# A change to a kernel

A Trainium2 kernel in raw Bass. Each change is traced through the code before it is run; then its result is given, and at the end why.

## The inputs

From the reference program:

~~~python
kernel_name = 'mk_recurrent_d1_jaxref_r4_818ee7'
_drawn_inputs = setup_inputs
def setup_inputs(seed: int=0):
    np.random.seed(seed)
    _w = jnp.asarray
    def _L0_attn_setup():
        import jax, jax.numpy as jnp
        import numpy as np
        THETA_BASE = 10000.0
        def _rope_tables(head_dim, seq_len):
            inv_freq = 1.0 / THETA_BASE ** (jnp.arange(0, head_dim, 2, dtype=jnp.float32) / head_dim)
            pos = jnp.arange(seq_len, dtype=jnp.float32)
            angles = pos[:, None] * inv_freq[None, :]
            angles = jnp.concatenate([angles, angles], axis=1)
            return (jnp.cos(angles), jnp.sin(angles))
        def _apply_rope(x, cos, sin):
            hd = x.shape[-1]
            x1, x2 = (x[..., :hd // 2], x[..., hd // 2:])
            rotated = jnp.concatenate([-x2, x1], axis=-1)
            return x * cos + rotated * sin
        key = jax.random.key(seed)
        ks = jax.random.split(key, 5)
        b, s, d = (2, 512, 256)
        x = jax.random.normal(ks[0], (b, s, d), dtype=jnp.float32)
        scale = 1.0 / np.sqrt(d)
        W_q = jax.random.normal(ks[1], (d, d), dtype=jnp.float32) * scale
        W_k = jax.random.normal(ks[2], (d, d), dtype=jnp.float32) * scale
        W_v = jax.random.normal(ks[3], (d, d), dtype=jnp.float32) * scale
        W_o = jax.random.normal(ks[4], (d, d), dtype=jnp.float32) * scale
        return {'x': x, 'W_q': W_q, 'W_k': W_k, 'W_v': W_v, 'W_o': W_o}
    _L0_attn_in = _L0_attn_setup()
    def _L0_ffn_setup():
        import jax, jax.numpy as jnp
        import numpy as np
        DIM = 256
        MLP_MULT = 4
        NUM_EXPERTS = 8
        EXPERT_HIDDEN = MLP_MULT * DIM // NUM_EXPERTS
        key = jax.random.key(seed)
        k_x, k_r, k_fc, k_pj = jax.random.split(key, 4)
        x = jax.random.normal(k_x, (4, 1024, DIM), dtype=jnp.float32)
        w_router = jax.random.normal(k_r, (NUM_EXPERTS, DIM), dtype=jnp.float32) * (1.0 / np.sqrt(DIM))
        w_fc = jax.random.normal(k_fc, (NUM_EXPERTS, EXPERT_HIDDEN, DIM), dtype=jnp.float32) * (1.0 / np.sqrt(DIM))
        w_proj = jax.random.normal(k_pj, (NUM_EXPERTS, DIM, EXPERT_HIDDEN), dtype=jnp.float32) * (1.0 / np.sqrt(EXPERT_HIDDEN))
        return {'x': x, 'w_router': w_router, 'w_fc': w_fc, 'w_proj': w_proj}
    _L0_ffn_in = _L0_ffn_setup()
    _d = {'L0_attn_x': _L0_attn_in['x'], 'L0_attn_W_q': _L0_attn_in['W_q'], 'L0_attn_W_k': _L0_attn_in['W_k'], 'L0_attn_W_v': _L0_attn_in['W_v'], 'L0_attn_W_o': _L0_attn_in['W_o'], 'L0_ffn_w_router': _L0_ffn_in['w_router'], 'L0_ffn_w_fc': _L0_ffn_in['w_fc'], 'L0_ffn_w_proj': _L0_ffn_in['w_proj']}
    _x0 = _d['L0_attn_x']
    _d['L0_attn_x'] = jax.random.normal(jax.random.fold_in(jax.random.key(seed), 1), (16, 1024, 256), dtype=_x0.dtype)
    del _x0
    return _d
def setup_inputs(seed=0):
    import zlib
    import numpy as np
    out = dict(_drawn_inputs(seed))
    spreads = {}
    factors = {}
    for name, (base, spread) in spreads.items():
        noise = np.random.default_rng([zlib.crc32(name.encode()), seed]).standard_normal(out[name].shape)
        drawn = base * np.exp(spread * noise) if base else spread * noise
        out[name] = jnp.asarray(drawn.astype(out[name].dtype))
    for name, factor in factors.items():
        out[name] = (out[name] * factor).astype(out[name].dtype)
    return out
~~~

## The kernel

This version passes the check below. Parts that the changes do not touch are left out, as marked.

~~~python
from contextlib import ExitStack
import numpy as np
import concourse.bass as bass
from concourse import mybir
F32 = mybir.dt.float32
BF16 = mybir.dt.bfloat16
F32R = mybir.dt.float32r
U32 = mybir.dt.uint32
ALU = mybir.AluOpType
ACT = mybir.ActivationFunctionType
P = 128
B, S, D = 16, 1024, 256
H, HD = 16, 16
E, HID = 8, 128
EPS = 1e-5
GH = 4
NG = H // GH
GW = GH * HD
TOK = 512
SUB = TOK // P
NT = B * S // TOK
TPB = S // TOK
DC = D // P
PARTS = 3
SLOT_Q = (0, 0, 0, 1, 1, 2)
SLOT_K = (0, 1, 2, 0, 1, 0)
KS = len(SLOT_Q) * HD
VW = 2 * HD
VP = HD + 1
V_ROW = GH * VP
LOWEST = -3.0e38
NB = S // P
NS = NT * SUB
V_COLS = NB * V_ROW + VW - VP
KM = KS + PARTS
LOADS = 2 * len(SLOT_Q) + 1
LOAD = 16 * LOADS
BLK = 256
NBLK = B * S // BLK + E
def routing_tables(nc, ctx):
    slot = ctx.enter_context(nc.sbuf_tensor("slot", [P, NS], U32))
    block_expert = ctx.enter_context(nc.sbuf_tensor("block_expert", [P, NBLK], U32))
    return slot, block_expert
XS = 8
def expert_operands(nc, ctx):
    xs_sb = ctx.enter_context(nc.sbuf_tensor("xs_sb", [P, XS, BLK // P, D], F32))
    w_all = ctx.enter_context(nc.sbuf_tensor("w_all", [P, E, DC * HID + D], F32))
    xs_loaded = [ctx.enter_context(nc.semaphore(f"xs_loaded{r}")) for r in range(XS)]
    weights_loaded = ctx.enter_context(nc.semaphore("weights_loaded"))
# ... lines 50 to 52 left out
def constants(nc, ctx):
    ident_f = ctx.enter_context(nc.sbuf_tensor("ident_f", [P, P], F32))
    ident_b = ctx.enter_context(nc.sbuf_tensor("ident_b", [P, P], BF16))
    mask = ctx.enter_context(nc.sbuf_tensor("mask", [P, S], F32))
    return ident_f, ident_b, mask
def first_operands(nc, ctx):
    q = ctx.enter_context(nc.sbuf_tensor("q_st0", [KM, S // 512, GH * 512], BF16))
    k = ctx.enter_context(nc.sbuf_tensor("k_st0", [KM, S // 512, GH * 512], BF16))
# ... lines 61 to 66 stand in the diff
        dst, part = (q, k)[a], (SLOT_Q, SLOT_K)[a][slot]
        src = parts_dram[:, a, part].rearrange("(b c) (d g h) t -> b g d c (h t)", c=TPB, g=NG, h=GH)[b, r]
        sp.dma_start(dst[slot:KS:len(SLOT_Q)], src).then_inc(loaded, 16)
# ... lines 70 to 83 stand in the diff
    w_all_raw = sb("w_all_raw", [P, DC, NQKV])
    w_all_hl = [sb(f"w_all_{n}", [P, DC, NQKV], F32R) for n in ("hi", "lo")]
    rope_sb = sb("rope_sb", [P, 2, S])
# ... lines 87 to 95 left out
    xT_hl = [sb(f"xT_{n}", [P, 2, DC, TOK], F32R) for n in ("hi", "lo")]
    rope_s = sb("rope_s", [P, 2, 2, TOK])
    roped = sb("roped", [P, 2, 2, TOK])
# ... lines 99 to 130 stand in the diff
    w_hi_cut = sem("w_hi_cut")
    w_lo_cut = sem("w_lo_cut")
    consts_zeroed = sem("consts_zeroed")
    consts_ready = sem("consts_ready")
# ... lines 135 to 143 left out
    logits_ready = sem("logits_ready")
    v_ready = sem("v_ready")
    qk_ready = sem("qk_ready")
    qk_used = sem("qk_used")
    product = sem("product")
    part1_done = sem("part1_done")
    rest_ready = sem("rest_ready")
    part2_done = sem("part2_done")
    part3_done = sem("part3_done")
# ... lines 153 to 162 stand in the diff
        return [w[:, c, a * D:(a + 1) * D].rearrange("p (d g h) -> p g d h", g=NG, h=GH) for w in w_all_hl]
    IDENT, ONES, CONSTS = 1, 4, 9
    CUTS = 2 * DC + 1
    FIRST_GROUP_AT = 10
    NM = 2 * NT
    block = ctx.enter_context(nc.Block())
    @block.sync
    def _(sp):
        def load_x(t):
            sp.dma_start(x_sb[:, t % XR], x[t].rearrange("(s p) d -> p s d", p=P)).then_inc(x_loaded[t % XR], 16)
        def store_xn(t):
            sp.dma_start(xn_dram[t], xn[:, t % 2].rearrange("p s d -> p (s d)")).then_inc(xn_stored[t % 2], 16)
# ... lines 175 to 181 left out
        sp.dma_start(w_all_raw[:], w_all.rearrange("(c p) n -> p c n", p=P)).then_inc(w_loaded, 16)
        load_x(1)
        sp.dma_start(rope_sb[:], rope).then_inc(tables_loaded, 16)
        sp.dma_start(ids_sb[:], expert_ids).then_inc(tables_loaded, 16)
# ... lines 186 to 343 left out
    def _(dve):
# ... lines 345 to 376 left out
        def rotate(m):
            t, a = divmod(m, 2)
            u, at = m % 2, (t % TPB) * TOK
            cos, sin = (rope_sb[:, i, at:at + TOK] for i in range(2))
            first, second = ps_qk[2 * u], ps_qk[2 * u + 1]
# ... lines 382 to 386 left out
            times(rope_s[:, u, 1], first, sin).then_inc(product, 1)
            times(first[:], first, cos).then_inc(product, 1)
# ... lines 389 to 391 left out
            if m >= 2:
                dve.wait_ge(rest_ready, m - 1)
            dve.wait_ge(product, 4 * m + 3)
# ... lines 395 to 415 stand in the diff
                ln_stats(t + 2)
                ln_aggregate(t + 2)
# ... lines 418 to 463 stand in the diff
            if t > 0:
                pe.wait_ge(xT_lo_ready, DC * t)
            for s in subs:
                pe.wait_ge(xn_ready, SUB * t + s + 1)
                for c in range(DC):
                    mm = nc.tensor.transpose(ps_f[c][:, s * P:(s + 1) * P], xn[:, t % 2, s, c * P:(c + 1) * P],
                                             ident[:])
                mm.then_inc(f_ready, 1)
        PASSES = [(c, i, j) for c in range(DC) for i, j in ((0, 0), (0, 1), (1, 0))]
        def three_passes(out, lhs, rhs):
            for c, i, j in PASSES:
                mm = nc.tensor.matmul(out, lhs(i, c), rhs(j, c), start=((c, i, j) == PASSES[0]),
                                      stop=((c, i, j) == PASSES[-1]))
            return mm
        def values(n):
            t, s = divmod(n, SUB)
            if n >= 2:
                pe.wait_ge(v_ready, n - 1)
            three_passes(ps_vr[n % 2][:, 0:D + E], lambda i, c: xT_hl[i][:, t % 2, c, s * P:(s + 1) * P],
                         lambda j, c: w_all_hl[j][:, c, 2 * D:NQKV]).then_inc(vr_ready, 1)
        def heads(m, k):
            t, a = divmod(m, 2)
            cols = slice((2 * a + k) * P, (2 * a + k + 1) * P)
            if m >= 2:
                pe.wait_ge(qk_used, 2 * (m - 2) + k + 1)
            three_passes(ps_qk[2 * (m % 2) + k][:], lambda i, c: w_all_hl[i][:, c, cols],
                         lambda j, c: xT_hl[j][:, t % 2, c, :]).then_inc(qk_ready, 1)
        pe.wait_ge(consts_ready, IDENT)
        transpose_xn(0, range(SUB))
        pe.wait_ge(w_lo_cut, CUTS)
        for m in range(NM):
            t, a = divmod(m, 2)
            pe.wait_ge(xT_lo_ready, DC * (t + 1))
            values(2 * m)
            if a == 1 and t + 1 < NT:
                transpose_xn(t + 1, (2, 3))
            heads(m, 0)
            values(2 * m + 1)
# ... lines 502 to 523 stand in the diff
        return ctx.enter_context(nc.psum_tensor(name, [P, width], F32))
# ... lines 525 to 540 stand in the diff
    PB = 4
    probs = sb("probs", [P, PB, GH, 512])
# ... lines 543 to 548 stand in the diff
    ps_cols = [bank(f"ps_cols{i}") for i in range(CB)]
    ps_ctx = bank("ps_ctx")
# ... lines 551 to 557 stand in the diff
    cols_ready = sem("cols_ready")
    exp_done = sem("exp_done")
    masked = sem("masked")
    pv_done = sem("pv_done")
    ctx_copied = sem("ctx_copied")
    ctx_stored = [sem(f"ctx_stored{c}") for c in range(HALVES)]
# ... lines 564 to 567 left out
    STEPS = []
    for c in range(HALVES):
        for j in range(IB * (c + 1)):
            q0 = max(P * j, 512 * c)
            STEPS.append((c, j, q0, 512 * (c + 1) - q0, len([s for s in STEPS if s[5]]), q0 == P * j))
    NS = len(STEPS)
    HALF_END = [IB, NS]
    N_DIAG = NB
    ITEMS = [(2, 3), (0, 0), (1, 2), (0, 2), (1, 3), (1, 0), (3, 1), (3, 3),
# ... lines 577 to 579 left out
    NI = len(ITEMS)
    MAX_OPS = 4
    HALF_ITEMS = NI // 2
# ... lines 583 to 596 left out
    def events():
        rows, maxima = iter(range(NI)), iter((1, 0))
        steps = iter(range(-1, NS - 1))
        names = {"R": ("row", rows), "M": ("max", maxima), "V": ("values", steps)}
# ... lines 601 to 630 stand in the diff
    def small_bank(i):
# ... lines 632 to 638 stand in the diff
            body(n, n % RING, n == 0, n == N - 1)
    block = ctx.enter_context(nc.Block())
    CLEARS = NBLK * BLK // (4 * P)
    CLEAR_GROUPS = 9
    CLEARED = CLEARS // CLEAR_GROUPS
    def subs_scattered(n):
        at = [NT * SUB * max(m - CLEAR_GROUPS, 0) // (N - CLEAR_GROUPS) for m in (n, n + 1)]
        return range(*at)
# ... lines 647 to 649 left out
    def _(sp):
# ... lines 651 to 653 left out
        def load_max(n, r, c):
            sp.wait_ge(max_moved, 2 * n + c + 1)
            sp.dma_start(q_st[r][KS:KM, c, :], max_T[:, c, :]).then_inc(max_loaded[c], 16)
        def store_ctx(n, b, r, c):
            sp.wait_ge(ctx_copied, 2 * n + c + 1)
            sp.dma_start(ctx_dram[b * TPB + c, r], ctx_raw[:, c]).then_inc(ctx_stored[c], 16)
        def load_xn(t):
            sp.dma_start(xn_sb[:, t % 2].rearrange("p s d -> p (s d)"), xn_dram[t]).then_inc(xn_loaded[t % 2], 16)
# ... lines 662 to 670 left out
        def group(n, b, r, first, last):
# ... lines 672 to 693 left out
            if n == EXPERT_WEIGHTS_AT:
                for d in range(DC):
                    sp.dma_start(w_all[:, :, d * HID:(d + 1) * HID],
                                 w_fc[d * P:(d + 1) * P].rearrange("p (e h) -> p e h", e=E)).then_inc(weights_loaded, 16)
                sp.dma_start(w_all[:, :, DC * HID:], w_proj).then_inc(weights_loaded, 16)
            if last:
                for u in range(2):
                    sp.wait_ge(scattered[u], 16 * NT * SUB // 2)
# ... lines 702 to 712 left out
    def _(pool):
        for r in range(RING):
            nc.gpsimd.memset(k_st[r][KS:KM], 1.0).then_inc(ones_set, 1)
        pool.wait_ge(ones_set, RING)
        for r in range(1, RING):
            nc.gpsimd.memset(v_st[r][:, NB * V_ROW:], 0.0).then_inc(ones_set, 1)
        pool.wait_ge(ones_set, 2 * RING - 1)
        nc.gpsimd.memset(zeros[:], 0.0).then_inc(zeros_set, 1)
# ... lines 721 to 726 stand in the diff
                pool.indirect_dma_start(out=xs_dram[:, :],
                                        out_offset=bass.IndirectOffsetOnAxis(ap=token_row[:, s:s + 1], axis=0),
                                        in_=xn_sb[:, u, s % SUB, :], in_offset=None).then_inc(scattered[u], 16)
        def group(n, r, first, last):
            for k, (c, j, q0, w, diag_before, diag) in enumerate(STEPS):
                if k == SCATTER_STEP:
                    scatter(n)
                if diag:
                    pool.wait_ge(exp_done, GH * (NS * n + k + 1))
                    pool.nop(nofuse=True)
                    tri = probs[:, k % PB, :, 0:P]
                    nc.gpsimd.affine_select(out=tri, in_=tri, compare_op=ALU.is_ge, fill=0.0, base=0,
                                            pattern=[[0, GH], [1, P]], channel_multiplier=-1).then_inc(masked, 1)
        groups(pool, group)
        for u in range(2):
            pool.wait_ge(scattered[u], 16 * NT * SUB // 2)
    @block.scalar
    def _(act):
        def move_max(n, c, slot, bank):
            act.wait_ge(slot_ready, slot + 1)
# ... lines 747 to 773 left out
    def _(dve):
        def row_item(m, t, slot, bank):
            i, h = ITEMS[t]
            n = (i + 1) * P
            done = NI * m + t
            if done >= 2:
                dve.wait_ge(rows_done, done - 1)
            dve.wait_ge(slot_ready, slot + 1)
            dve.nop(nofuse=True)
            at = h * IB + i % IB
            nc.vector.tensor_tensor_reduce(out=dump[:, done % 2, 0:n], in0=ps_rows[:, 512 * bank:512 * bank + n],
                                           in1=mask[:, S - n:S],
                                           scale=1.0, scalar=LOWEST, op0=ALU.add, op1=ALU.max,
                                           accum_out=row_max[:, i // IB, at:at + 1]).then_inc(rows_done, 1)
        def split_max(m, c, i):
            chain = MAX_OPS * (2 * m + c)
            mp = max_parts[:, c]
            if i == 0:
                dve.wait_ge(rows_done, NI * m + HALF_ITEMS * (c + 1))
                if m > 0:
                    dve.wait_ge(max_moved, 2 * (m - 1) + c + 1)
                nc.vector.tensor_scalar(mp[:, 0], row_max[:, c], -1.0, None, ALU.mult).then_inc(max_chain, 1)
            elif i == 1:
                dve.wait_ge(max_chain, chain + 1)
                nc.vector.scalar_tensor_tensor(max_rest[:, c], row_max[:, c], -1.0, mp[:, 0],
                                               ALU.mult, ALU.subtract).then_inc(max_chain, 1)
            elif i == 2:
                dve.wait_ge(max_chain, chain + 2)
                nc.vector.tensor_scalar(mp[:, 1], max_rest[:, c], 1.0, None, ALU.mult).then_inc(max_chain, 1)
# ... lines 803 to 812 stand in the diff
                    split_max(n, 1, i)
            else:
                for t in range(NI):
                    row_item(n + 1, t, *PLACES[n]["row", t][:2])
                    if t < MAX_OPS:
# ... lines 818 to 823 stand in the diff
        def banks_free(before):
            if before["row"]:
# ... lines 826 to 831 stand in the diff
            q0 = h * 512 + (i % IB) * P
            n = (i + 1) * P
            for c in range((n + 511) // 512):
                w = min(512, n - 512 * c)
                for a in range(0, P, VW):
                    mm = nc.tensor.matmul(ps_rows[a:a + VW, 512 * (bank + c):512 * (bank + c) + w],
                                          q_st[r][0:KS, i // IB, q0 + a:q0 + a + VW],
                                          k_st[r][0:KS, c, h * 512:h * 512 + w], start=True, stop=True,
                                          tile_position=(0, a))
            mm.then_inc(slot_ready, 1)
        def transpose_max(n, c, slot, bank, before):
            banks_free(before)
            pe.wait_ge(max_chain, MAX_OPS * (2 * n + c + 1))
            pe.nop(nofuse=True)
            parts = max_parts[:, c].rearrange("p a n -> p (a n)")
            for a in range(0, PARTS * GH * IB, VW):
# ... lines 848 to 853 stand in the diff
                pe.wait_ge(masked, N_DIAG * n + diag_before + 1)
            else:
                pe.wait_ge(exp_done, GH * (NS * n + k + 1))
# ... lines 857 to 860 left out
            o = q0 - 512 * c
            for h in range(GH):
                mm = nc.tensor.matmul(ps_ctx[VW * h:VW * (h + 1), o:o + w], v_st[r][:, j * V_ROW + VP * h:j * V_ROW + VP * h + VW],
                                      probs[:, k % PB, h, 0:w], start=(j == 0), stop=(j == IB * (c + 1) - 1),
# ... lines 865 to 872 stand in the diff
            r1 = (r + 1) % RING
            if not last:
                pe.wait_ge(operands_loaded[r1], LOAD * ((n + 1) // RING + 1))
            for k, (c, j, q0, w, diag_before, diag) in enumerate(STEPS):
                if j == 0:
                    pe.wait_ge(max_loaded[c], 16 * (n + 1))
                for h in range(GH):
                    if not (first and GH * k + h < CB):
                        pe.wait_ge(exp_done, GH * (NS * n + k) + h - CB + 1)
                    k0 = h * 512 + (j % IB) * P
                    for a in range(0, P, VW):
                        mm = nc.tensor.matmul(ps_cols[(GH * k + h) % CB][a:a + VW, 0:w],
                                              k_st[r][:, j // IB, k0 + a:k0 + a + VW],
# ... lines 886 to 896 stand in the diff
                            values(n - 1, (r - 1) % RING, NS - 1)
        groups(pe, group)
        values(N - 1, RING - 1, NS - 1)
def expert_output_phase(nc, ctx, xs_dram, expert_in, ident, block_expert, g_dram, x, w_o, ctx_dram, token_row,
                        out):
    def sb(name, shape, dt=F32):
        return ctx.enter_context(nc.sbuf_tensor(name, shape, dt))
    def bank(name):
        return ctx.enter_context(nc.psum_tensor(name, [P, 512], F32))
    def sem(name):
        return ctx.enter_context(nc.semaphore(name))
# ... lines 908 to 917 left out
    xs_sb, w_all, xs_loaded, weights_loaded = expert_in
# ... lines 919 to 1122 left out
    def _(pe):
# ... lines 1124 to 1160 left out
        def project(t):
            u = t % 2
            pe.wait_ge(cT_ready, DC * (t + 1))
            for i in range(2):
                if t >= 2:
                    pe.wait_ge(y_used, 2 * (t - 2) + i + 1)
                for s in (2 * i, 2 * i + 1):
                    for c in range(DC):
                        mm = nc.tensor.matmul(ps_y[u][i][:, (s % 2) * D:(s % 2 + 1) * D],
# ... lines 1170 to 1182 left out
        pe.wait_ge(xsT_ready, NBLK)
        spread_inverse(0)
        spread_inverse(1)
        pe.wait_ge(leaky_done, NBLK)
        pe.wait_ge(gated, NBLK)
# ... lines 1188 to 1191 left out
def gated_attention(nc, x, w_all, w_o, w_fc, w_proj, rope, expert_ids, out):
    parts_dram = nc.dram_tensor("parts_dram", (NT, 2, PARTS, D, TOK), BF16, kind="Internal").ap()
    v_dram = nc.dram_tensor("v_dram", (NT, NG, P, SUB * V_ROW), F32, kind="Internal").ap()
    ctx_dram = nc.dram_tensor("ctx_dram", (NT, NG, P, TOK), F32, kind="Internal").ap()
    xn_dram = nc.dram_tensor("xn_dram", (NT, P, SUB * D), F32, kind="Internal").ap()
    xs_dram = nc.dram_tensor("xs_dram", (NBLK * BLK, D), F32, kind="Internal").ap()
    g_dram = nc.dram_tensor("g_dram", (NBLK * BLK, D), F32, kind="Internal").ap()
    x_t = x.rearrange("b (u t) d -> (b u) t d", t=TOK)
    out_t = out.rearrange("b (u t) d -> (b u) t d", t=TOK)
# ... lines 1201 to 1214 stand in the diff
def rope_table():
    inv = (1.0 / np.float32(10000.0) ** (np.arange(0, HD, 2, dtype=np.float32) / np.float32(HD))).astype(np.float32)
    angle = np.arange(S, dtype=np.float32)[:, None] * inv[None, :]
    both = np.stack([np.cos(angle), np.sin(angle)]).transpose(2, 0, 1)
    both = np.broadcast_to(both[:, None], (HD // 2, H, 2, S))
    return np.ascontiguousarray(both.reshape(P, 2, S), dtype=np.float32)
def kernel(**inputs):
# ... lines 1222 to 1238 left out
    args = [nc.dram_tensor(k, v.shape, mybir.dt.from_np(v.dtype), kind="ExternalInput").ap()
            for k, v in arrays.items()]
    args.append(nc.dram_tensor("out_0_dram", (B, S, D), F32, kind="ExternalOutput").ap())
# ... lines 1242 to 1244 left out
~~~

## The check

Each version is built for the chip and then run in the instruction-level simulator with its race detector on. The run must end, and the outputs must be finite and agree with the reference within bounds. A version can fail by a data race, a semaphore race, a deadlock, NaN or inf, wrong values, a read of memory that it has not written, or a refusal by the build. The simulator fills memory that was never written with NaN and refuses most reads of bytes that still belong to an earlier tile. The race detector takes semaphore waits and drains, with what follows from them, as order. Queue order serves between TensorE's matmuls and transposes, except in the row-tile case below; on another engine it does not order a compute instruction's write after an earlier compute instruction's read, whatever the distance. It also counts as data races, when nothing orders them, two engines on one PSUM bank and 32-partition quadrant, reads included; two matmuls from different row tiles of one tiling mode into one bank and quadrant; and two Pool instructions in which different Q7 cores both read or both write the same 16 partitions, the cores being counted from each operand's start partition. A wait on an engine's compute instruction covers its earlier compute instructions. Most reads of SBUF or PSUM bytes last written under another tensor's name are refused, padding included.

## Change 1, to the kernel above

~~~diff
--- before.py
+++ after.py
@@ -61,6 +61,16 @@
     v = ctx.enter_context(nc.sbuf_tensor("v_st0", [P, V_COLS], F32))
     loaded = ctx.enter_context(nc.semaphore("operands_loaded0"))
     return q, k, v, loaded
+def first_maxima(nc, ctx):
+    row_max = ctx.enter_context(nc.sbuf_tensor("row_max", [P, S // 512, GH * 512 // P], F32))
+    dump = ctx.enter_context(nc.sbuf_tensor("dump", [P, 2, S], BF16))
+    rows_done = ctx.enter_context(nc.semaphore("rows_done"))
+    return row_max, dump, rows_done
+def choice(nc, ctx):
+    def sb(name, shape, dt=F32):
+        return ctx.enter_context(nc.sbuf_tensor(name, shape, dt))
+    return (sb("logits", [P, NS, E]), sb("ids_sb", [P, E]), sb("earlier", [P, P], BF16), sb("ones_b", [P, P], BF16),
+            sb("lower_e", [P, E, E]), sb("block_start", [P, B * S // BLK]), sb("block_id", [P, NBLK]))
 def load_operand(sp, i, parts_dram, v_dram, b, r, q, k, v, loaded):
     if i < 2 * len(SLOT_Q):
         a, slot = divmod(i, len(SLOT_Q))
@@ -70,14 +80,16 @@
     else:
         src = v_dram[:, r].rearrange("(b c) p n -> b p c n", c=TPB)[b]
         sp.dma_start(v[:, 0:NB * V_ROW].rearrange("p (c n) -> p c n", c=TPB), src).then_inc(loaded, 16)
-def project_phase(nc, ctx, x, w_all, rope, expert_ids, parts_dram, v_dram, xn_dram, tables, first_in, consts):
+def project_phase(nc, ctx, x, w_all, rope, expert_ids, parts_dram, v_dram, xn_dram, first_in, first_max, chosen_from,
+                  consts):
     def sb(name, shape, dt=F32):
         return ctx.enter_context(nc.sbuf_tensor(name, shape, dt))
     def bank(name):
         return ctx.enter_context(nc.psum_tensor(name, [P, 512], F32))
     def sem(name):
         return ctx.enter_context(nc.semaphore(name))
-    slot, block_expert = tables
+    row_max, dump, rows_done = first_max
+    logits, ids_sb, earlier, ones_b, lower_e, block_start, block_id = chosen_from
     ident, ident_b, mask = consts
     NQKV = w_all.shape[1]
     XR = 3
@@ -99,32 +111,9 @@
     rest = sb("rest", [P, 2, 2 * TOK])
     v_sb = sb("v_sb", [P, 2, NG, SUB, V_ROW])
     parts = sb("parts", [P, 2, 2, PARTS, 2 * TOK], BF16)
-    logits = sb("logits", [P, NS, E])
-    ids_sb = sb("ids_sb", [P, E])
-    ids_low = sb("ids_low", [P, E])
-    best = sb("best", [P, NS])
-    is_best = sb("is_best", [P, NS, E])
-    first_best = sb("first_best", [P, NS])
-    onehot = sb("onehot", [P, E, NS], BF16)
-    earlier = sb("earlier", [P, P], BF16)
-    ones_b = sb("ones_b", [P, P], BF16)
-    lower_e = sb("lower_e", [P, E, E])
-    sub_total = sb("sub_total", [P, E], BF16)
-    before_sub = sb("before_sub", [P, E, NS], BF16)
-    block_start = sb("block_start", [P, B * S // BLK])
-    block_id = sb("block_id", [P, NBLK])
-    exceeds = sb("exceeds", [P, E, B * S // BLK])
-    n_blocks = sb("n_blocks", [P, E])
-    lower_n = sb("lower_n", [P, E, E])
-    first_block = sb("first_block", [P, E])
-    end_block = sb("end_block", [P, E])
-    first_row = sb("first_row", [P, E])
-    past = sb("past", [P, NBLK, E])
-    expert = sb("expert", [P, NBLK])
-    row_of = sb("row_of", [P, E, NS])
-    ps_f = [bank(f"ps_f{i}") for i in range(2)]
+    pairs = [ctx.enter_context(nc.psum_tensor(f"ps_{n}", [P, 1024], F32)) for n in ("f", "vr")]
+    ps_f, ps_vr = [[pair[:, 512 * i:512 * (i + 1)] for i in range(2)] for pair in pairs]
     ps_qk = [bank(f"ps_qk{i}") for i in range(4)]
-    ps_vr = [bank(f"ps_vr{i}") for i in range(2)]
     x_loaded = [sem(f"x_loaded{u}") for u in range(XR)]
     w_loaded = sem("w_loaded")
     tables_loaded = sem("tables_loaded")
@@ -153,10 +142,8 @@
     parts_stored = [sem(f"parts_stored{u}") for u in range(2)]
     v_stored = [sem(f"v_stored{u}") for u in range(2)]
     xn_stored = [sem(f"xn_stored{u}") for u in range(2)]
-    route = sem("route")
-    totals_ready = sem("totals_ready")
-    counts_ready = sem("counts_ready")
-    ranks_ready = sem("ranks_ready")
+    first_scores = sem("first_scores")
+    FIRST_ITEMS = [(i, h) for i in range(NB) for h in range(GH)]
     def by_group(w, a):
         return w[:, :, a * D:(a + 1) * D].rearrange("p c (g d h) -> p c g d h", g=NG, h=GH)
     def cut_columns(c, a):
@@ -395,21 +382,18 @@
             nc.vector.tensor_tensor(roped[:, u, 0], first[:], rope_s[:, u, 0], ALU.subtract).then_inc(qk_used, 1)
             dve.wait_ge(product, 4 * m + 4)
             nc.vector.tensor_tensor(roped[:, u, 1], second[:], rope_s[:, u, 1], ALU.add).then_inc(qk_used, 1)
-        def choose():
-            dve.wait_ge(logits_ready, NS)
-            nc.vector.tensor_reduce(best[:], logits[:], axis=mybir.AxisListType.X, op=ALU.max).then_inc(route, 1)
-            nc.vector.tensor_scalar_add(ids_low[:], ids_sb[:], -float(E)).then_inc(route, 1)
-            dve.wait_ge(route, 2)
-            nc.vector.tensor_tensor(is_best[:], logits[:], best[:].unsqueeze(2).broadcast_to((P, NS, E)),
-                                    ALU.is_equal).then_inc(route, 1)
-            dve.wait_ge(route, 3)
-            nc.vector.tensor_tensor(is_best[:], is_best[:], ids_low[:].unsqueeze(1).broadcast_to((P, NS, E)),
-                                    ALU.mult).then_inc(route, 1)
-            dve.wait_ge(route, 4)
-            nc.vector.tensor_reduce(first_best[:], is_best[:], axis=mybir.AxisListType.X, op=ALU.min).then_inc(route, 1)
-            dve.wait_ge(route, 5)
-            nc.vector.tensor_tensor(onehot[:], first_best[:].unsqueeze(1).broadcast_to((P, E, NS)),
-                                    ids_low[:].unsqueeze(2).broadcast_to((P, E, NS)), ALU.is_equal).then_inc(route, 1)
+        def first_row_item(n):
+            i, h = FIRST_ITEMS[n]
+            width = (i + 1) * P
+            if n >= 2:
+                dve.wait_ge(rows_done, n - 1)
+            dve.wait_ge(first_scores, n + 1)
+            dve.nop(nofuse=True)
+            at = h * (512 // P) + i % (512 // P)
+            nc.vector.tensor_tensor_reduce(out=dump[:, n % 2, 0:width], in0=pairs[n % 2][:, 0:width],
+                                           in1=mask[:, S - width:S],
+                                           scale=1.0, scalar=LOWEST, op0=ALU.add, op1=ALU.max,
+                                           accum_out=row_max[:, i * P // 512, at:at + 1]).then_inc(rows_done, 1)
         for m in range(NM):
             t, a = divmod(m, 2)
             if a == 0 and t + 2 < NT:
@@ -418,46 +402,9 @@
             if a == 1 and t + 1 < NT:
                 xT_lo(t + 1)
             rotate(m)
-        choose()
-        ROUTED = 6
-        dve.wait_ge(totals_ready, 1)
         dve.wait_ge(consts_ready, CONSTS)
-        nc.vector.tensor_copy(sub_total[:], ps_f[0][:, 0:2 * E].rearrange("p (e a) -> p e a", a=2)[:, :, 0])\
-            .then_inc(route, 1)
-        dve.wait_ge(route, ROUTED + 1)
-        nc.vector.tensor_tensor(before_sub[:], earlier[:].unsqueeze(1).broadcast_to((P, E, NS)),
-                                sub_total[:].unsqueeze(2).broadcast_to((P, E, NS)), ALU.mult).then_inc(route, 1)
-        dve.wait_ge(counts_ready, 1)
-        nc.vector.tensor_tensor(exceeds[:], ps_f[1][:, 0:E].unsqueeze(2).broadcast_to((P, E, B * S // BLK)),
-                                block_start[:].unsqueeze(1).broadcast_to((P, E, B * S // BLK)),
-                                ALU.is_gt).then_inc(route, 1)
-        dve.wait_ge(route, ROUTED + 3)
-        nc.vector.tensor_reduce(n_blocks[:], exceeds[:], axis=mybir.AxisListType.X, op=ALU.add).then_inc(route, 1)
-        dve.wait_ge(route, ROUTED + 4)
-        nc.vector.tensor_tensor(lower_n[:], lower_e[:], n_blocks[:].unsqueeze(1).broadcast_to((P, E, E)),
-                                ALU.mult).then_inc(route, 1)
-        dve.wait_ge(route, ROUTED + 5)
-        nc.vector.tensor_reduce(first_block[:], lower_n[:], axis=mybir.AxisListType.X, op=ALU.add).then_inc(route, 1)
-        dve.wait_ge(route, ROUTED + 6)
-        nc.vector.tensor_scalar(first_row[:], first_block[:], float(BLK), None, ALU.mult).then_inc(route, 1)
-        nc.vector.tensor_tensor(end_block[:], first_block[:], n_blocks[:], ALU.add).then_inc(route, 1)
-        dve.wait_ge(route, ROUTED + 8)
-        for j in range(2):
-            dve.wait_ge(ranks_ready, j + 1)
-            nc.vector.tensor_tensor(row_of[:, 4 * j:4 * j + 4], ps_qk[j][:].rearrange("p (e s) -> p e s", e=4),
-                                    first_row[:, 4 * j:4 * j + 4].unsqueeze(2).broadcast_to((P, 4, NS)),
-                                    ALU.add).then_inc(route, 1)
-        nc.vector.tensor_tensor(past[:], block_id[:].unsqueeze(2).broadcast_to((P, NBLK, E)),
-                                end_block[:].unsqueeze(1).broadcast_to((P, NBLK, E)), ALU.is_ge).then_inc(route, 1)
-        dve.wait_ge(route, ROUTED + 11)
-        nc.vector.tensor_tensor(row_of[:], row_of[:], onehot[:], ALU.mult).then_inc(route, 1)
-        nc.vector.tensor_reduce(expert[:], past[:], axis=mybir.AxisListType.X, op=ALU.add).then_inc(route, 1)
-        dve.wait_ge(route, ROUTED + 13)
-        nc.vector.tensor_reduce(best[:], row_of[:].rearrange("p e s -> p s e"), axis=mybir.AxisListType.X,
-                                op=ALU.add).then_inc(route, 1)
-        nc.vector.tensor_scalar(block_expert[:], expert[:], float(E - 1), None, ALU.min).then_inc(route, 1)
-        dve.wait_ge(route, ROUTED + 15)
-        nc.vector.tensor_copy(slot[:], best[:]).then_inc(route, 1)
+        for n in range(len(FIRST_ITEMS)):
+            first_row_item(n)
     @block.tensor
     def _(pe):
         def transpose_xn(t, subs):
@@ -502,22 +449,26 @@
             if a == 0 and t + 1 < NT:
                 transpose_xn(t + 1, (0, 1))
             heads(m, 1)
-        pe.wait_ge(route, 6)
-        pe.wait_ge(consts_ready, CONSTS)
-        for e in range(E):
-            mm = nc.tensor.matmul(ps_f[0][:, 2 * e:2 * e + 2], onehot[:, e, :], ones_b[:, 0:2], start=True, stop=True)
-        mm.then_inc(totals_ready, 1)
-        pe.wait_ge(route, 7)
-        nc.tensor.matmul(ps_f[1][:, 0:E], ones_b[:], sub_total[:], start=True, stop=True).then_inc(counts_ready, 1)
-        pe.wait_ge(route, 8)
-        pe.wait_ge(qk_used, 2 * NM)
-        for j in range(2):
-            nc.tensor.matmul(ps_qk[j][:], earlier[:], onehot[:, 4 * j:4 * j + 4, :].rearrange("p e s -> p (e s)"),
-                             start=True, stop=False)
-            nc.tensor.matmul(ps_qk[j][:], ones_b[:], before_sub[:, 4 * j:4 * j + 4, :].rearrange("p e s -> p (e s)"),
-                             start=False, stop=True).then_inc(ranks_ready, 1)
-def attention_phase(nc, ctx, parts_dram, v_dram, ctx_dram, xn_dram, xs_dram, token_row, w_fc, w_proj, expert_in, first_in,
-                    consts):
+        def first_row_item(n):
+            i, h = FIRST_ITEMS[n]
+            if n >= 2:
+                pe.wait_ge(rows_done, n - 1)
+            q0 = h * 512 + i * P % 512
+            width = (i + 1) * P
+            for c in range((width + 511) // 512):
+                w = min(512, width - 512 * c)
+                for a in range(0, P, VW):
+                    mm = nc.tensor.matmul(pairs[n % 2][a:a + VW, 512 * c:512 * c + w],
+                                          first_in[0][0:KS, i * P // 512, q0 + a:q0 + a + VW],
+                                          first_in[1][0:KS, c, h * 512:h * 512 + w], start=True, stop=True,
+                                          tile_position=(0, a))
+            mm.then_inc(first_scores, 1)
+        pe.wait_ge(first_in[3], LOAD)
+        pe.wait_ge(v_ready, NS)
+        for n in range(len(FIRST_ITEMS)):
+            first_row_item(n)
+def attention_phase(nc, ctx, parts_dram, v_dram, ctx_dram, xn_dram, xs_dram, tables, w_fc, w_proj, expert_in, first_in,
+                    first_max, chosen_from, consts):
     def sb(name, shape, dt=F32):
         return ctx.enter_context(nc.sbuf_tensor(name, shape, dt))
     def bank(name, width=512):
@@ -525,16 +476,18 @@
     def sem(name):
         return ctx.enter_context(nc.semaphore(name))
     N = B * NG
+    SUBS = NT * SUB
     RING = NG
     HALVES = S // 512
     IB = 512 // P
     q_st = [first_in[0]] + [sb(f"q_st{r}", [KM, HALVES, GH * 512], BF16) for r in range(1, RING)]
     k_st = [first_in[1]] + [sb(f"k_st{r}", [KM, HALVES, GH * 512], BF16) for r in range(1, RING)]
     v_st = [first_in[2]] + [sb(f"v_st{r}", [P, V_COLS]) for r in range(1, RING)]
-    dump = sb("dump", [P, 2, S], BF16)
+    row_max, dump, rows_done = first_max
+    token_row, block_expert = tables
+    logits, ids_sb, earlier, ones_b, lower_e, block_start, block_id = chosen_from
     xs_sb, w_all, xs_loaded, weights_loaded = expert_in
     _, ident_b, mask = consts
-    row_max = sb("row_max", [P, HALVES, GH * IB])
     max_parts = sb("max_parts", [P, HALVES, PARTS, GH * IB], BF16)
     max_rest = sb("max_rest", [P, HALVES, GH * IB])
     max_T = sb("max_T", [PARTS * GH * IB, HALVES, P], BF16)
@@ -543,6 +496,22 @@
     ctx_raw = sb("ctx_raw", [P, HALVES, 512])
     xn_sb = sb("xn_sb", [P, 2, SUB, D])
     zeros = sb("zeros", [P, 4 * D])
+    ids_low = sb("ids_low", [P, E])
+    best = sb("best", [P, SUBS])
+    is_best = sb("is_best", [P, SUBS, E])
+    first_best = sb("first_best", [P, SUBS])
+    onehot = sb("onehot", [P, E, SUBS], BF16)
+    sub_total = sb("sub_total", [P, E], BF16)
+    before_sub = sb("before_sub", [P, E, SUBS], BF16)
+    exceeds = sb("exceeds", [P, E, B * S // BLK])
+    n_blocks = sb("n_blocks", [P, E])
+    lower_n = sb("lower_n", [P, E, E])
+    first_block = sb("first_block", [P, E])
+    end_block = sb("end_block", [P, E])
+    first_row = sb("first_row", [P, E])
+    past = sb("past", [P, NBLK, E])
+    expert = sb("expert", [P, NBLK])
+    row_of = sb("row_of", [P, E, SUBS])
     RB = 4
     ps_rows = bank("ps_rows", RB * 512)
     CB = 3
@@ -551,7 +520,10 @@
     ones_set = sem("ones_set")
     operands_loaded = [first_in[3]] + [sem(f"operands_loaded{r}") for r in range(1, RING)]
     slot_ready = sem("slot_ready")
-    rows_done = sem("rows_done")
+    route = sem("route")
+    totals_ready = sem("totals_ready")
+    counts_ready = sem("counts_ready")
+    ranks_ready = sem("ranks_ready")
     max_moved = sem("max_moved")
     max_chain = sem("max_chain")
     max_loaded = [sem(f"max_loaded{c}") for c in range(HALVES)]
@@ -601,30 +573,42 @@
         return [(k, h, (names[x][0], next(names[x][1]))) for k in range(NS) for h in range(GH) for x in ORDER[k][h]]
     EVENTS = events()
     assert "M" not in ORDER[-1][-1]
+    TOTALS, COUNTS, RANKS = (3, 7), (4, 7), ((5, 7), (5, 23))
+    CHOICES = (TOTALS, COUNTS) + RANKS
+    CHOICE_READ = (7, 9, 15, 16)
+    CHOICE_DONE = 22
+    def in_order(n):
+        out = []
+        for k, h, what in EVENTS:
+            if happens(what, n):
+                out.append((k, h, what))
+                if what[0] == "row" and (n, what[1]) in CHOICES:
+                    out.append((k, h, ("choice", CHOICES.index((n, what[1])))))
+        return out
     def in_group(n):
-        return [(k, h, what) for k, h, what in EVENTS if what[0] != "values" and happens(what, n)]
+        return [(k, h, what) for k, h, what in in_order(n) if what[0] != "values"]
     def happens(what, n):
         return not (n == 0 and what == ("values", -1) or
                     n == N - 1 and (what[0] == "row" or what == ("max", 0)))
     def place():
-        uses = [[("row", t) for t in range(NI)] + [("max", 0)]] + \
+        uses = [[("max", 0)]] + \
                [[what for _, _, what in in_group(n)] for n in range(N)]
         out, last, number = [], {}, 0
-        left = {"row": 0, "max": 0}
+        left = {"row": NI, "max": 0, "choice": 0}
         for whats in uses:
             pos, placed = 0, {}
             for what in whats:
                 wide = what[0] == "row" and ITEMS[what[1]][0] >= IB
                 pos += pos % 2 if wide else 0
                 banks = [(pos + i) % RB for i in range(2 if wide else 1)]
-                before = {"row": 0, "max": 0}
+                before = {"row": 0, "max": 0, "choice": 0}
                 for kind, count in [last[b] for b in banks if b in last]:
                     before[kind] = max(before[kind], count)
                 left[what[0]] += 1
                 last.update({b: (what[0], left[what[0]]) for b in banks})
                 placed[what] = (number, banks[0], before)
                 pos += len(banks)
-                number += 1
+                number += what[0] != "choice"
             out.append(placed)
         return out
     FIRST_ROWS, *PLACES = place()
@@ -632,7 +616,7 @@
         return ps_rows[:, 512 * i:512 * (i + 1)].bitcast(BF16)
     def moves_after(n, k, h):
         k0, h0 = (k, h - 1) if h > 0 else (k - 1, GH - 1)
-        return [what for kk, hh, what in in_group(n) if (kk, hh) == (k0, h0) and what[0] != "row"]
+        return [what for kk, hh, what in in_group(n) if (kk, hh) == (k0, h0) and what[0] == "max"]
     assert (GH * NS) % CB == 0 and NS % PB == 0
     def groups(eng, body):
         for n in range(N):
@@ -721,6 +705,7 @@
         def scatter(n):
             if n == CLEAR_GROUPS:
                 pool.wait_ge(xs_cleared, 16 * CLEARS)
+                pool.wait_ge(route, CHOICE_DONE)
             for s in subs_scattered(n):
                 t, u = s // SUB, s // SUB % 2
                 pool.wait_ge(xn_loaded[u], 16 * (t // 2 + 1))
@@ -803,10 +788,83 @@
             else:
                 dve.wait_ge(max_chain, chain + 3)
                 nc.vector.tensor_tensor(mp[:, 2], max_rest[:, c], mp[:, 1], ALU.subtract).then_inc(max_chain, 1)
-        for t in range(NI):
-            row_item(0, t, *FIRST_ROWS["row", t][:2])
-            if HALF_ITEMS <= t < HALF_ITEMS + MAX_OPS:
-                split_max(0, 0, t - HALF_ITEMS)
+        def choose(n, t, bank):
+            if (n, t) == (0, 7):
+                nc.vector.tensor_reduce(best[:], logits[:], axis=mybir.AxisListType.X, op=ALU.max).then_inc(route, 1)
+                nc.vector.tensor_scalar_add(ids_low[:], ids_sb[:], -float(E)).then_inc(route, 1)
+            if (n, t) == (0, 23):
+                dve.wait_ge(route, 2)
+                nc.vector.tensor_tensor(is_best[:], logits[:], best[:].unsqueeze(2).broadcast_to((P, SUBS, E)),
+                                        ALU.is_equal).then_inc(route, 1)
+            if (n, t) == (1, 7):
+                dve.wait_ge(route, 3)
+                nc.vector.tensor_tensor(is_best[:], is_best[:], ids_low[:].unsqueeze(1).broadcast_to((P, SUBS, E)),
+                                        ALU.mult).then_inc(route, 1)
+            if (n, t) == (1, 23):
+                dve.wait_ge(route, 4)
+                nc.vector.tensor_reduce(first_best[:], is_best[:], axis=mybir.AxisListType.X,
+                                        op=ALU.min).then_inc(route, 1)
+            if (n, t) == (2, 7):
+                dve.wait_ge(route, 5)
+                nc.vector.tensor_tensor(onehot[:], first_best[:].unsqueeze(1).broadcast_to((P, E, SUBS)),
+                                        ids_low[:].unsqueeze(2).broadcast_to((P, E, SUBS)),
+                                        ALU.is_equal).then_inc(route, 1)
+            if (n, t) == TOTALS:
+                dve.wait_ge(totals_ready, 1)
+                both = ps_rows[:, 512 * bank:512 * bank + 2 * E].rearrange("p (e a) -> p e a", a=2)
+                nc.vector.tensor_copy(sub_total[:], both[:, :, 0]).then_inc(route, 1)
+            if (n, t) == (3, 23):
+                dve.wait_ge(route, 7)
+                nc.vector.tensor_tensor(before_sub[:], earlier[:].unsqueeze(1).broadcast_to((P, E, SUBS)),
+                                        sub_total[:].unsqueeze(2).broadcast_to((P, E, SUBS)), ALU.mult).then_inc(route, 1)
+            if (n, t) == COUNTS:
+                dve.wait_ge(counts_ready, 1)
+                count = ps_rows[:, 512 * bank:512 * bank + E]
+                nc.vector.tensor_tensor(exceeds[:], count.unsqueeze(2).broadcast_to((P, E, B * S // BLK)),
+                                        block_start[:].unsqueeze(1).broadcast_to((P, E, B * S // BLK)),
+                                        ALU.is_gt).then_inc(route, 1)
+            if (n, t) == (4, 15):
+                dve.wait_ge(route, 9)
+                nc.vector.tensor_reduce(n_blocks[:], exceeds[:], axis=mybir.AxisListType.X, op=ALU.add).then_inc(route, 1)
+            if (n, t) == (4, 21):
+                dve.wait_ge(route, 10)
+                nc.vector.tensor_tensor(lower_n[:], lower_e[:], n_blocks[:].unsqueeze(1).broadcast_to((P, E, E)),
+                                        ALU.mult).then_inc(route, 1)
+            if (n, t) == (4, 25):
+                dve.wait_ge(route, 11)
+                nc.vector.tensor_reduce(first_block[:], lower_n[:], axis=mybir.AxisListType.X, op=ALU.add)\
+                    .then_inc(route, 1)
+            if (n, t) == (4, 29):
+                dve.wait_ge(route, 12)
+                nc.vector.tensor_scalar(first_row[:], first_block[:], float(BLK), None, ALU.mult).then_inc(route, 1)
+                nc.vector.tensor_tensor(end_block[:], first_block[:], n_blocks[:], ALU.add).then_inc(route, 1)
+            for j in range(2):
+                if (n, t) == RANKS[j]:
+                    dve.wait_ge(route, 14)
+                    dve.wait_ge(ranks_ready, j + 1)
+                    rank = ps_rows[:, 512 * bank:512 * (bank + 1)].rearrange("p (e s) -> p e s", e=4)
+                    nc.vector.tensor_tensor(row_of[:, 4 * j:4 * j + 4], rank,
+                                            first_row[:, 4 * j:4 * j + 4].unsqueeze(2).broadcast_to((P, 4, SUBS)),
+                                            ALU.add).then_inc(route, 1)
+            if (n, t) == (6, 7):
+                dve.wait_ge(route, 16)
+                nc.vector.tensor_tensor(past[:], block_id[:].unsqueeze(2).broadcast_to((P, NBLK, E)),
+                                        end_block[:].unsqueeze(1).broadcast_to((P, NBLK, E)),
+                                        ALU.is_ge).then_inc(route, 1)
+            if (n, t) == (6, 23):
+                nc.vector.tensor_tensor(row_of[:], row_of[:], onehot[:], ALU.mult).then_inc(route, 1)
+            if (n, t) == (7, 7):
+                dve.wait_ge(route, 18)
+                nc.vector.tensor_reduce(expert[:], past[:], axis=mybir.AxisListType.X, op=ALU.add).then_inc(route, 1)
+            if (n, t) == (7, 23):
+                nc.vector.tensor_reduce(best[:], row_of[:].rearrange("p e s -> p s e"), axis=mybir.AxisListType.X,
+                                        op=ALU.add).then_inc(route, 1)
+            if (n, t) == (8, 3):
+                dve.wait_ge(route, 20)
+                nc.vector.tensor_scalar(block_expert[:], expert[:], float(E - 1), None, ALU.min).then_inc(route, 1)
+                nc.vector.tensor_copy(token_row[:], best[:]).then_inc(route, 1)
+        for i in range(MAX_OPS):
+            split_max(0, 0, i)
         def group(n, r, first, last):
             if last:
                 for i in range(MAX_OPS):
@@ -818,6 +876,8 @@
                         split_max(n, 1, t)
                     if HALF_ITEMS <= t < HALF_ITEMS + MAX_OPS:
                         split_max(n + 1, 0, t - HALF_ITEMS)
+                    bank = PLACES[n]["choice", CHOICES.index((n, t))][1] if (n, t) in CHOICES else None
+                    choose(n, t, bank)
         groups(dve, group)
     @block.tensor
     def _(pe):
@@ -826,6 +886,8 @@
                 pe.wait_ge(rows_done, before["row"])
             if before["max"]:
                 pe.wait_ge(max_moved, before["max"])
+            if before["choice"]:
+                pe.wait_ge(route, CHOICE_READ[before["choice"] - 1])
         def row_item(r, t, slot, bank, before):
             i, h = ITEMS[t]
             banks_free(before)
@@ -848,6 +910,24 @@
                 b = min(a + VW, PARTS * GH * IB)
                 mm = nc.tensor.transpose(small_bank(bank)[a:b, 0:P], parts[:, a:b], ident_b[:], tile_position=(0, a))
             mm.then_inc(slot_ready, 1)
+        def choice_matmul(which, slot, bank, before):
+            banks_free(before)
+            at = ps_rows[:, 512 * bank:512 * (bank + 1)]
+            if which == 0:
+                pe.wait_ge(route, 6)
+                for e in range(E):
+                    mm = nc.tensor.matmul(at[:, 2 * e:2 * e + 2], onehot[:, e, :], ones_b[:, 0:2], start=True, stop=True)
+                mm.then_inc(totals_ready, 1)
+            elif which == 1:
+                pe.wait_ge(route, 7)
+                nc.tensor.matmul(at[:, 0:E], ones_b[:], sub_total[:], start=True, stop=True).then_inc(counts_ready, 1)
+            else:
+                pe.wait_ge(route, 8)
+                j = which - 2
+                nc.tensor.matmul(at, earlier[:], onehot[:, 4 * j:4 * j + 4, :].rearrange("p e s -> p (e s)"),
+                                 start=True, stop=False)
+                nc.tensor.matmul(at, ones_b[:], before_sub[:, 4 * j:4 * j + 4, :].rearrange("p e s -> p (e s)"),
+                                 start=False, stop=True).then_inc(ranks_ready, 1)
         def values(n, r, k):
             c, j, q0, w, diag_before, diag = STEPS[k]
             if diag:
@@ -865,8 +945,6 @@
                                       tile_position=(0, VW * h))
             mm.then_inc(pv_done, 1)
         pe.wait_ge(operands_loaded[0], LOAD)
-        for t in range(NI):
-            row_item(0, t, *FIRST_ROWS["row", t])
         transpose_max(0, 0, *FIRST_ROWS["max", 0])
         pe.wait_ge(ones_set, 2 * RING - 1)
         def group(n, r, first, last):
@@ -886,11 +964,13 @@
                                               q_st[r][:, c, h * 512 + q0 - 512 * c:(h + 1) * 512],
                                               start=True, stop=True, tile_position=(0, a))
                     mm.then_inc(cols_ready, 1)
-                    for what, arg in [e[2] for e in EVENTS if e[:2] == (k, h) and happens(e[2], n)]:
+                    for what, arg in [e[2] for e in in_order(n) if e[:2] == (k, h)]:
                         if what == "row":
                             row_item(r1, arg, *PLACES[n][what, arg])
                         elif what == "max":
                             transpose_max(n + 1 - arg, arg, *PLACES[n][what, arg])
+                        elif what == "choice":
+                            choice_matmul(arg, *PLACES[n][what, arg])
                         elif arg >= 0:
                             values(n, r, arg)
                         else:
@@ -1201,14 +1281,17 @@
     with ExitStack() as whole:
         token_row, block_expert = routing_tables(nc, whole)
         consts = constants(nc, whole)
-        first_in = first_operands(nc, whole)
-        with ExitStack() as ctx:
-            project_phase(nc, ctx, x_t, w_all, rope, expert_ids, parts_dram, v_dram, xn_dram,
-                          (token_row, block_expert), first_in, consts)
         expert_in = expert_operands(nc, whole)
-        with ExitStack() as ctx:
-            attention_phase(nc, ctx, parts_dram, v_dram, ctx_dram, xn_dram, xs_dram, token_row, w_fc, w_proj, expert_in,
-                            first_in, consts)
+        with ExitStack() as first:
+            first_in = first_operands(nc, first)
+            first_max = first_maxima(nc, first)
+            chosen_from = choice(nc, first)
+            with ExitStack() as ctx:
+                project_phase(nc, ctx, x_t, w_all, rope, expert_ids, parts_dram, v_dram, xn_dram, first_in, first_max,
+                              chosen_from, consts)
+            with ExitStack() as ctx:
+                attention_phase(nc, ctx, parts_dram, v_dram, ctx_dram, xn_dram, xs_dram, (token_row, block_expert), w_fc,
+                                w_proj, expert_in, first_in, first_max, chosen_from, consts)
         with ExitStack() as ctx:
             expert_output_phase(nc, ctx, xs_dram, expert_in, consts[0], block_expert, g_dram, x_t, w_o, ctx_dram,
                                 token_row, out_t)
~~~

### Trace

1. The hunks in order.
 - New `first_maxima` (row_max, dump, rows_done) and `choice` (logits, ids_sb, earlier, ones_b, lower_e, block_start, block_id).
 - `project_phase`: the routing buffers leave. ps_f and ps_vr become halves of two [P,1024] PSUM tensors. New `first_scores` and `FIRST_ITEMS`.
 - Project DVE: `choose` and its tail go, `first_row_item` comes. Project PE: the routing matmuls go, score matmuls come.
 - `attention_phase`: routing buffers and semaphores arrive. `in_order` and `place` learn "choice". Pool waits `CHOICE_DONE`. DVE gets `choose(n, t, bank)`, PE gets `choice_matmul`, and both lose their 32 opening row items.
 - Top level: `expert_in` is allocated before both phases, and `first_in` sits in an inner stack.

2. PSUM. Project: two tensors of 4096 B (4 banks) plus four ps_qk give 8. Attention: 4+3+1 = 8, unchanged. Each 512-column half is one bank, so no matmul crosses a bank.

3. SBUF in the project phase. Newly live: xs_sb 8·2·256·4 = 16384 and w_all 8·512·4 = 16384. Printed project tensors: w_all_raw 6208, its two cuts 12416, rope_sb 8192, xT 16384, rope_s, roped and rest 24576, v_sb 8704, parts 24576. x_sb and xn, as used, add about 12288 and 8192. That is 121536. Outer: constants and tables about 5664, expert 32768, first operands 18620, row_max and dump 4224, choice about 5440. The total is about 188 KB against about 212,800 B; the declarations at 87 to 95 are left out beyond x_sb and xn, so an exact total cannot be formed. Attention: about 167 KB printed before, plus roughly 18 KB of routing buffers and 5.4 KB of choice, near 191 KB. Room remains in both.

4. Does PE overwrite ps_f while it is being read? Item 0 writes `pairs[0]`. The last trip, m = 63, had `pe.wait_ge(xT_lo_ready, DC * (t + 1))` with t = 31, which is all low cuts. A low cut needs the high one, so both readers are past.

5. Does item 1 overwrite ps_vr too early? `pe.wait_ge(v_ready, NS)` has the global NS = 32·4 = 128, equal to the 2·64 `values` calls. The logits reader is not printed, but `values(n)` rewrites columns 0:D+E after only `v_ready` n-1, so v_ready has to follow the logits read in the passing version.

6. Project ring. PE item n and DVE item n both wait rows_done n-1, so item n-2 is finished: its bank pair and its dump half are free. DVE waits `first_scores` n+1. Trip 0: (0,0), width 128, first_scores 1. Trip 16: (4,0), width 640, c = 0 with w 512 and c = 1 with w 128, both inside the 1024 columns. Trip 31: (7,3), width 1024, waits rows_done 30 and first_scores 32. `h * 512 + i * P % 512` parses as h·512 + (i·P mod 512), matching `(i % IB) * P`. The accumulator column h·4 + i%4 in half i//4 is the old address. No accumulation spans matmuls; each has start and stop.

7. Operands of these items. q and k are loaded on `first_in[3]`, awaited at LOAD = 16·13 = 208. The loading calls are left out; with FIRST_GROUP_AT = 10 and 32 tiles, thirteen loads fit at 10 to 22. Only partitions 0:96 are read, so the unset rows 96:99 stay untouched. DVE reads `mask` after `consts_ready, CONSTS` (9). Which increment is mask's is not printed; 9 is the highest named count.

8. rows_done carries 32 = NI into attention. `split_max(0,0,0)` wants 16 and holds. `split_max(0,1,0)` wants 32 and holds. `row_item(1,0)` has done = 32 and waits 31, which covers item 30, the last user of dump half 0. `left = {"row": NI...}` makes the first attention row 33, equal to its increment. Is row_max half 0 rewritten before split_max has read it? i == 2 waits chain+2, which completes both reads before row_item(1,0).

9. Slots. FIRST_ROWS now holds max 0 as number 0, bank 0; PE raises slot_ready to 1 and ACT waits slot+1 = 1. Group 0 starts again at bank 0 with before["max"] = 1. Choices do not raise `number`, and `choice_matmul` does not touch slot_ready, so counts agree. `moves_after` now filters on "max", so ACT sees no choice.

10. Route counts by hand. (0,7): 1, 2. (0,23): 3. (1,7): 4. (1,23): 5. (2,7): 6 onehot. (3,7): 7. (3,23): 8. (4,7): 9. (4,15): 10. (4,21): 11. (4,25): 12. (4,29): 13, 14. (5,7): 15. (5,23): 16. (6,7): 17. (6,23): 18. (7,7): 19. (7,23): 20. (8,3): 21, 22. CHOICE_READ (7,9,15,16) names exactly the four PSUM readers, and CHOICE_DONE = 22 is the last.

11. Places without a wait of their own. VectorE needs a semaphore wait or an explicit drain even for its own read after write; the Trainium skill's VectorE page says that DRAIN does not make it safe. (6,23) needs 16, met by the wait at (6,7). (7,23) needs row_of at 18, met at (7,7). (8,3) waits 20, which covers expert 19 and best 20. Rewriting best at (7,23) follows its read at 3, awaited at (1,7). (0,7) reads logits and ids_sb across the phase end, as token_row crossed it formerly.

12. Deadlock among choices? PE places totals right after row 7 of group 3 and waits route 6, made by DVE in group 2. DVE finishes row 7, then waits totals_ready. The next PE user of that bank waits route 7, which needs only that matmul. Counts wait 7. Ranks wait 8, while DVE's wait for 14 is met in group 4. A choice's own before-row count is at most row t's, done before DVE reaches choose. Two engines on a choice bank are separated by totals_ready, counts_ready or ranks_ready one way and route the other.

13. Pool. `subs_scattered` is empty for n < 9; at n = 9 it is range(0,2), after route 22. DVE reaches (8,3) without anything from Pool's group 9, so no cycle appears. Later scatters need no further wait.

14. Operands and names. onehot, before_sub, earlier and ones_b are BF16 matmul inputs in SBUF, outputs are F32 in PSUM, and DVE reads one PSUM tensor each time. Local NS is the step count, and the routing shapes in `attention_phase` that formerly used NS use SUBS = 128. Stacks nest last-in first-out. The expert phase takes its tables from the outer stack.

15. No fault is found. The riskiest new access is the score matmul into ps_vr after the projections; `pe.wait_ge(v_ready, NS)` closes it. What remains is in unprinted lines: mask's count, the first-group loads and SBUF room. The forecast is a pass.

Verdict before the run: it passes the check (chance of passing: 84 in 100).

### Result

The version passed the check. It also gave the right result on a Trainium2 chip.

## Why change 1 passed

A near version deadlocked:

~~~text
DeadlockException: Deadlock detected!
simulate(): machine quiescent with 40 timeline(s) still parked — deadlock:
  core 0 I-10402: parked on SemWait { wait: SyncWait { sync_type: semaphore, id: 161, ant_name: Some("pv_done"), wait_mode: sem_ge_imm, wait_value: Some(52), wait_reg: None }, receive_overhead_ns: 4 }
  core 0 I-18230: parked on SemWait { wait: SyncWait { sync_type: semaphore, id: 149, ant_name: Some("slot_ready"), wait_mode: sem_ge_imm, wait_value: Some(156), wait_reg: None }, receive_overhead_ns: 11 }
[cut]
~~~

From that version to this one:

~~~diff
--- before.py
+++ after.py
@@ -609,5 +609,5 @@
                 placed[what] = (number, banks[0], before)
                 pos += len(banks)
-                number += 1
+                number += what[0] != "choice"
             out.append(placed)
         return out
~~~

The easiest place to break is the slot count. ACT and DVE wait `slot_ready, slot + 1`, with `slot` the `number` given by `place()`. On PE only `row_item` and `transpose_max` end in `mm.then_inc(slot_ready, 1)`; `choice_matmul` raises `totals_ready`, `counts_ready` or `ranks_ready` instead. So a choice takes a bank but must take no number, which `number += what[0] != "choice"` ensures.

The near version had `number += 1`. After TOTALS (3, 7) each consumer waited one increment too many, after COUNTS (4, 7) two. Its message shows a wait for `slot_ready` 156. The opening max plus groups 0 to 3 use 1 + 4·34 = 137 increments, so 156 falls in group 4, past row 7, where the item's own increment is the 154th. The consumer waits for two later PE items. PE likely stands behind work that needs this consumer; the message is cut before PE's wait. The other parked wait, `pv_done` 52 = 4·12 + 4, is in group 4 too; its line is not printed.

The rule comes from the code: the expected count must cover the item's own increment, and PE must be able to issue that many increments without the consumer that waits. The reuse of the choice banks and Pool's scatter are ordered by `CHOICE_READ = (7, 9, 15, 16)` and `CHOICE_DONE = 22`, which match the recounted `route` increments.

The trace in hindsight. The forecast was right. Step 9 decided it: "Choices do not raise `number`, and `choice_matmul` does not touch slot_ready", and the near version broke the first of these two facts while the second stayed as it was. Steps 10 and 12 closed the `route` counts and the bank reuse.

Steps 3, 4, 5, 7 and 11 rested partly on left-out lines: the declarations of x_sb and xn, VectorE's wait for the high cuts, the reader of the logits in ps_vr, the first-group load calls, which `consts_ready` increment is mask's, and VectorE's wait for the ids_sb load. The build and the passing run settle that space suffices, that the thirteen loads reach `LOAD`, and that the checker finds these reads ordered.

To carry over. When a new kind of entry joins a schedule that numbers items for a semaphore wait, check that it advances the number exactly when its instruction increments that semaphore, even if it shares the same banks.
